# A change to a kernel

A Trainium2 kernel in raw Bass. Each change is traced through the code before it is run; then its result is given, and at the end why.

## The inputs

The reference program's inputs, by name, type and shape:

~~~text
x: float32 [512, 512]
src: int32 [8704]
dst: int32 [8704]
edge_type_4: int32 [8704]
edge_weight: float32 [8704]
L0_gnn_Wqkv: float32 [1536, 512]
L0_gnn_bqkv: float32 [1536]
L0_gnn_Wo: float32 [512, 512]
L0_gnn_bo: float32 [512]
L0_gnn_W1: float32 [512, 512]
L0_gnn_b1: float32 [512]
L0_gnn_g1: float32 [512]
L0_gnn_beta1: float32 [512]
L0_gnn_g2: float32 [512]
L0_gnn_beta2: float32 [512]
L1_gnn_W: float32 [512, 512]
L1_gnn_b: float32 [512]
L2_gnn_self_W: float32 [512, 512]
L2_gnn_self_b: float32 [512]
L2_gnn_rel_W: float32 [4, 512, 512]
L2_gnn_rel_b: float32 [4, 512]
L2_gnn_ln1_w: float32 [512]
L2_gnn_ln1_b: float32 [512]
L2_gnn_W1: float32 [512, 1024]
L2_gnn_b1: float32 [1024]
L2_gnn_W2: float32 [1024, 512]
L2_gnn_b2: float32 [512]
L2_gnn_ln2_w: float32 [512]
L2_gnn_ln2_b: float32 [512]
L3_gnn_Wq: float32 [512, 512]
L3_gnn_Wk: float32 [512, 512]
L3_gnn_Wv: float32 [512, 512]
L3_gnn_Wo: float32 [512, 512]
L3_gnn_ln1_g: float32 [512]
L3_gnn_ln1_b: float32 [512]
L3_gnn_ln2_g: float32 [512]
L3_gnn_ln2_b: float32 [512]
L3_gnn_W1: float32 [512, 256]
L3_gnn_b1: float32 [256]
L3_gnn_W2: float32 [256, 512]
L3_gnn_b2: float32 [512]
~~~

## The kernel

This version passes the check below. Parts that the changes do not touch are left out, as marked.

~~~python
from contextlib import ExitStack
import numpy as np
import concourse.bass as bass
from concourse import mybir
F32, F32R = mybir.dt.float32, mybir.dt.float32r
F16, BF16 = mybir.dt.float16, mybir.dt.bfloat16
I32, U32, I16 = mybir.dt.int32, mybir.dt.uint32, mybir.dt.int16
ALU = mybir.AluOpType
ACT = mybir.ActivationFunctionType
AX_X = mybir.AxisListType.X
P = 128
N = 512
D = 512
T = N // P
K = D // P
E = 8704
CHUNKS = E // P
WINDOW = 3
GROUP = 4
CELLS = N * N
HEADS = 8
HD = D // HEADS
ITEMS = HEADS * T
RING = 4
TBLOCKS = CHUNKS // RING
CBLOCKS = (8, 9)
FIRST_PLACED = 2
BASE = 4736.0
MIDDLE = 2304.0
ROUND = 12582912.0
MASK = 1e9
OUT_OF_RANGE = float(2 ** 20)
EPS = 1e-5
WSLOTS = 3
SP = 6
assert E == CHUNKS * P and sum(CBLOCKS) == TBLOCKS and max(CBLOCKS) * RING * P <= 2 * MIDDLE < BASE
assert MIDDLE * (BASE + 1.0) < 2 ** 24 and MIDDLE * (BASE + 1.0) == 18 * (124 * 4736 + 4 * 4768)
assert RING == GROUP and CBLOCKS[1] == 9
WEIGHTS = ([("w0_q", K, D), ("w0_k", K, D), ("w0_v", K, D), ("w0_o", K, D), ("w0_1", K, D), ("w1", K, D), ("w2_self", K, D)]
           + [(f"w2_rel{r}", K, D) for r in range(4)]
           + [("w2_1a", K, D), ("w2_1b", K, D), ("w2_2a", K, D), ("w2_2b", K, D)]
           + [("w3_v", K, D), ("w3_q", K, D), ("w3_k", K, D), ("w3_o", K, D), ("w3_1", K, D // 2), ("w3_2", K // 2, D)])
W = {name: n for n, (name, _, _) in enumerate(WEIGHTS)}
QUARTERS = [(n, k) for n, (name, ks, _) in enumerate(WEIGHTS) for k in range(ks) if name != "w0_k"]
def psum_plan():
    plan, used = {}, [0] * 8
    def use(name, bank):
        plan[name] = (bank, used[bank])
        used[bank] += 1
    def attention(a):
        for m in range(ITEMS):
            use(("score", a, m), m % 4)
            use(("probT", a, m), 4 + m % 2)
        for p in range(HEADS // 2):
            use(("mix", a, p), 6 + p % 2)
    def tiles(name, first, n=4):
        for i in range(n):
            use((name, i), first + i % 4)
# ... lines 59 to 90 left out
PLAN = psum_plan()
PAIR = 2 * T
def item(m):
    p, i, e = m // PAIR, m % PAIR // 2, m % 2
    return p, i, e, 2 * p + e
W_LAST = {"w0_q": ("q0", 3), "w0_k": ("k0", 3), "w0_v": ("v0", 3), "w0_o": ("o0", 3), "w0_1": ("f0", 3), "w1": ("g1", 3),
          "w2_self": ("self2", 3), **{f"w2_rel{r}": ("msg", r, 3) for r in range(4)}, "w2_1a": ("hid2", 3), "w2_1b": ("hid2", 7), "w2_2a": ("f2", 3), "w2_2b": ("f2", 3),
          "w3_q": ("q3", 3), "w3_k": ("k3", 3), "w3_v": ("v3", 3), "w3_o": ("o3", 3), "w3_1": ("hid3", 1), "w3_2": ("f3", 3)}
def build(nc, x0, x0t, edges, edge_rows, edge_w, weights, rows_of, cols_of, rel_b, ident_d, iota_d, later_d, out):
    keys_dram = nc.dram_tensor("edge_keys", (1, E), F32, kind="Internal").ap()
    bias_dram = nc.dram_tensor("edge_bias", (CELLS, 1), F32, kind="Internal").ap()
    by_tile = lambda d: d.rearrange("(i p n) o -> p i (n o)", i=T, p=P)
    with ExitStack() as ctx:
        def sb(name, shape, dt):
            return ctx.enter_context(nc.sbuf_tensor(name, shape, dt))
        def region(*phases):
            made = {}
            for phase in phases[:-1]:
                with ExitStack() as c:
                    for name, shape, dt in phase:
                        made[name] = c.enter_context(nc.sbuf_tensor(name, shape, dt))
            for name, shape, dt in phases[-1]:
                made[name] = sb(name, shape, dt)
            return made
        def sem(name):
            return ctx.enter_context(nc.semaphore(name))
        bank = [ctx.enter_context(nc.psum_tensor(f"bank{b}", [P, 512], F32)) for b in range(8)]
        ident = sb("ident", [P, P], F32)
        iota = sb("iota", [P, 2 * N], F16)
        const = sb("const", [P, 4], F32)
        ef = sb("ef", [P, 3, CHUNKS], F32)
# ... lines 122 to 125 left out
        high_pair = sb("high_pair", [P, CHUNKS], F32)
        pair_dst = sb("pair_dst", [P, CHUNKS], F32)
        digit = sb("digit", [P, CHUNKS], F32)
        cell_at = sb("cell_at", [P, CHUNKS], U32)
        cols = sb("cols", [P, 18], F32)
        total_z = sb("total_z", [P, 40], F32)
# ... lines 132 to 136 left out
        peak = sb("peak", [P, 2 * ITEMS], F32)
        total = sb("total", [P, 2 * ITEMS], F32)
        scale = sb("scale", [P, 2 * ITEMS], F32)
        deg = sb("deg", [P, 6, T], F32)
        ones = sb("ones", [P, P], F32R)
        wh = [sb(f"wh{s}", [P, K, D], F32R) for s in range(WSLOTS)]
        wl = [sb(f"wl{s}", [P, K, D], F32R) for s in range(WSLOTS)]
        wraw = sb("wraw", [P, 3, D], F32)
        nbias = sb("nbias", [P, T, N], F32)
        xh = region([("keyb", [P, E + (WINDOW - 1) * P], F32)],
                    [("gap7", [P, 24 * 256], F32), ("ql", [P, K, N], F32R)],
                    [("counts", [P, 2, 2, T, N], I16), ("x", [P, T, D], F32), ("h", [P, T, D], F32),
                     ("rel_rows", [P, D], F32), ("deg_rows", [P, N], F32)])
        keyb, counts, x, h, rel_rows, deg_rows, ql = (xh[k] for k in ("keyb", "counts", "x", "h", "rel_rows", "deg_rows", "ql"))
        yk = region([("kl", [P, K, N], F32R)], [("y", [P, T, D], F32)])
        kl, y = yk["kl"], yk["y"]
        th = sb("th", [P, K, N], F32R)
# ... lines 154 to 156 left out
        second = sb("second", [P, 1], F32)
        ab = region([("ei", [P, 3, CHUNKS], I32), ("er", [CHUNKS, 2, P], I32), ("row_key", [CHUNKS, P], F32),
                     ("minus", [P, P], BF16), ("offset", [P, N], BF16)],
                    [("gap4", [P, 8 * 256], F32), ("whole", [P, 2, N], F32), ("rows", [P, D], F32), ("gap5", [P, 2 * 256], F32), ("counts0", [P, 2, 2, T, N], I16)],
                    [("rowh1", [P, T, D], F32R), ("rowl1", [P, T, D], F32R)],
                    [("rel_add", [P, 4, D], F32), ("gap6", [P, 8 * 256], F32), ("counth", [P, T, N], F32R), ("countl", [P, T, N], F32R)],
                    [("gap", [P, 24 * 256], F32), ("hidden", [P, 4, N], F32)],
                    [("qh", [P, K, N], F32R), ("kh", [P, K, N], F32R), ("v", [P, T, D], F32), ("sp", [P, 4, N], F32)])
        cc = region([("hot", [P, RING, 3, N], BF16), ("packed", [P, 8, N], F32), ("later", [P, WINDOW * P], F16), ("eq", [P, GROUP, WINDOW * P], F16)],
                    [("call", [P, T, N], F32), ("cph", [P, T, N], F32R), ("cpl", [P, T, N], F32R), ("waste", [P, N], F32)],
                    [("gap3", [P, T, N], F32), ("call2", [P, T, N], F32)],
                    [("hidh", [P, 8, N], F32R), ("hidl", [P, 8, N], F32R)],
                    [("msgh", [P, 2, T, D], F32R), ("msgl", [P, 2, T, D], F32R)],
                    [("probT", [P, 4, T, N], F32)])
        hidden, rows, whole, counts0, minus, offset = (ab[k] for k in ("hidden", "rows", "whole", "counts0", "minus", "offset"))
        waste = {False: cc["waste"], True: ab["gap"][:, 0:N]}
        qh, kh, v = (ab[k] for k in ("qh", "kh", "v"))
        sp = [ab["sp"][:, n, :] for n in range(4)] + [rel_rows, deg_rows]
        rowh1, rowl1, rel_add, counth, countl = (ab[k] for k in ("rowh1", "rowl1", "rel_add", "counth", "countl"))
        hot, packed, call, call2, cph, cpl = (cc[k] for k in ("hot", "packed", "call", "call2", "cph", "cpl"))
        later, eq = cc["later"], cc["eq"]
        ei, er, row_key = ab["ei"], ab["er"], ab["row_key"]
        msgh, msgl, hidh, hidl, probT = (cc[k] for k in ("msgh", "msgl", "hidh", "hidl", "probT"))
        full = [sem(f"full{b}") for b in range(8)]
        free = [sem(f"free{b}") for b in range(8)]
        s = {n: sem(n) for n in (
            "ld_edge", "ld_rows", "ld_ew", "ld_iota", "ld_later", "ld_ident", "ld_xt", "ld_x", "ld_w0", "ld_w1", "ld_w2", "cast0", "cast1", "w_low", "ld_rel", "ld_cols",
            "dve_chain", "act_chain", "pool_chain", "ld_k", "k_high", "k_low", "row_keys", "keys_stored", "dups", "placed", "dups_done", "w_high",
            "centre_set", "hot_ready", "hot_used1", "hot_used2",
            "x_high", "x_low", "res_ready", "rows_clear", "ld_bias", "add2_ready", "bias_init", "bias_cleared", "bias_loaded",
            "hi_ready", "unpacked", "q_high", "k_high2", "q_ready", "k_ready", "v_ready", "exped", "inverse", "scaled",
# ... lines 188 to 197 left out
        def wait_full(eng, name):
            b, n = PLAN[name]
            eng.wait_ge(full[b], n + 1)
        def wait_freed(eng, name):
            b, n = PLAN[name]
            eng.wait_ge(free[b], n + 1)
        def frees(ins, name):
            ins.then_inc(free[PLAN[name][0]], 1)
            return ins
        def ps(name):
            return bank[PLAN[name][0]]
        def chainer(eng, semaphore):
            count = [0]
            def link(ins):
                count[0] += 1
                ins.then_inc(semaphore, 1)
                eng.wait_ge(semaphore, count[0])
            return link
        block = ctx.enter_context(nc.Block())
        def piece(n, k):
            name, _, width = WEIGHTS[n]
            return weights[name][k * P:(k + 1) * P, :]
        @block.sync
        def _(sp_):
            eng = sp_
            eng.dma_start(er[:], edge_rows.rearrange("a c p -> c a p")).then_inc(s["ld_rows"], 16)
            eng.dma_start(ei[:], edges.rearrange("a p c -> p a c")).then_inc(s["ld_edge"], 16)
            eng.dma_start(iota[:], iota_d.to_broadcast([P, 2 * N])).then_inc(s["ld_iota"], 16)
            eng.dma_start(later[:], later_d).then_inc(s["ld_later"], 16)
            eng.dma_start(ew[:], edge_w).then_inc(s["ld_ew"], 16)
            eng.dma_start(y[:], x0t.rearrange("(k p) n -> p k n", p=P)).then_inc(s["ld_xt"], 16)
            def raw(q):
                n, k = QUARTERS[q]
                if q >= 3:
                    eng.wait_ge(s["w_low"], q - 2)
                width = WEIGHTS[n][2]
                eng.dma_start(wraw[:, q % 3, 0:width], piece(n, k)).then_inc(s[f"ld_w{q % 3}"], 16)
# ... lines 235 to 263 left out
        def _(pool):
            link = chainer(pool, s["pool_chain"])
            def cast(n):
                name, ks, width = WEIGHTS[n]
                if n >= WSLOTS:
                    before = WEIGHTS[n - WSLOTS][0]
                    wait_full(pool, W_LAST[before])
                pool.dma_start(wh[n % WSLOTS][:, 0:ks, 0:width], weights[name].rearrange("(k p) d -> p k d", p=P)).then_inc(s[f"cast{n % 2}"], 16)
            def low(n, parts=None):
                _, ks, width = WEIGHTS[n]
                if n >= 3:
                    pool.wait_ge(s[f"cast{n % 2}"], 16 * (n // 2 - (0 if n % 2 else 1)))
                for k in range(ks) if parts is None else parts:
                    q = QUARTERS.index((n, k))
                    pool.wait_ge(s[f"ld_w{q % 3}"], 16 * (q // 3 + 1))
                    if n < 3:
                        pool.wait_ge(s["w_high"], q + 1)
                    pool.tensor_tensor(wl[n % WSLOTS][:, k, 0:width], wraw[:, q % 3, 0:width], wh[n % WSLOTS][:, k, 0:width],
                                       ALU.subtract).then_inc(s["w_low"], 1)
# ... lines 283 to 287 left out
            def scale_rows(a, base, mask, work):
                for m in range(ITEMS):
                    p, i, e, hd = item(m)
                    c = base + m
                    pool.wait_ge(s["inverse"], c + 1)
                    pool.tensor_scalar(sp[m % SP][:], sp[m % SP][:], scale[:, c:c + 1], 1.0 if mask is None else mask(i), ALU.mult, ALU.mult)\
                        .then_inc(s["scaled"], 1)
                    if m in work:
                        low(*work[m])
            def next_residual(a, slot):
                wait_full(pool, ("score", a, ITEMS - 1))
                for i in range(T):
                    pool.tensor_tensor(y[:, i, :], x[:, i, :], par[:, slot, :], ALU.add).then_inc(s["res_ready"], 1)
# ... lines 301 to 310 left out
            pool.wait_ge(s["bias_cleared"], 16)
            for c in range(CHUNKS):
                if c % GROUP == 0:
                    pool.wait_ge(s["placed"], c // GROUP + 1)
                if c >= WINDOW:
                    pool.wait_ge(scattered[c % WINDOW], 16 * (c // WINDOW))
                pool.indirect_dma_start(out=bias_dram, out_offset=bass.IndirectOffsetOnAxis(ap=cell_at[:, c:c + 1], axis=0),
                                        in_=ewn[:, c:c + 1], in_offset=None,
                                        bounds_check=CELLS - 1, oob_is_err=False).then_inc(scattered[c % WINDOW], 16)
            for k in range(WINDOW):
                pool.wait_ge(scattered[k], 16 * len(range(k, CHUNKS, WINDOW)))
            pool.dma_start(nbias[:], by_tile(bias_dram)).then_inc(s["bias_loaded"], 16)
            low(2)
            cast(3)
            low(3)
            cast(4)
            cast(5)
            scale_rows(0, 0, None, {4 + 3 * j: (n, [f]) for j, (n, f) in enumerate((n, f) for n in (4, 5) for f in range(K))})
            pool.wait_ge(s["ld_x"], 16)
# ... lines 330 to 380 left out
        def _(pe):
            def begin(name):
                b, n = PLAN[name]
                if n:
                    pe.wait_ge(free[b], n)
            def finish(mm, name):
                mm.then_inc(full[PLAN[name][0]], 1)
            def bias(name, n):
                begin(name)
                row = slice(32 * n, 32 * n + 2)
                pe.matmul(ps(name)[:], ones[row, :], add2[row, :], start=True, stop=False)
            def product(name, left, right, ks=K, start=True, stop=True, ready=None):
                for k in range(ks):
                    if ready is not None:
                        ready(k)
                    (ah, al), (bh, bl) = left(k), right(k)
                    pe.matmul(ps(name)[:], al, bh, start=start and k == 0, stop=False)
                    pe.matmul(ps(name)[:], ah, bl, start=False, stop=False)
                    mm = pe.matmul(ps(name)[:], ah, bh, start=False, stop=stop and k == ks - 1)
                return mm
            def w_ready(n):
                pe.wait_ge(s["w_low"], QUARTERS.index((n, WEIGHTS[n][1] - 1)) + 1)
            def w_tile(n, c=None):
                def get(k):
                    cut = slice(0, WEIGHTS[n][2]) if c is None else slice(c * P, (c + 1) * P)
                    return wh[n % WSLOTS][:, k, cut], wl[n % WSLOTS][:, k, cut]
                return get
            def t_tile(i=None):
                cut = slice(0, N) if i is None else slice(i * P, (i + 1) * P)
                return lambda k: (th[:, k, cut], tl[:, k, cut])
            def chunk(c, total_c, sweep, slot, names, last):
                pe.wait_ge(s["hot_ready"], total_c)
                for n, name in enumerate(names):
                    i, kind = n % T, n // T
                    mm = pe.matmul(ps(name)[:], hot[:, slot, 0, i * P:(i + 1) * P], hot[:, slot, 1 + kind, :],
                                   start=False, stop=last, skip_group_check=True)
                    if last:
                        finish(mm, name)
                if not last:
                    mm.then_inc(s[f"hot_used{sweep}"], 1)
            def sweep(w, blocks, before, names):
                for name in names:
                    begin(name)
                    pe.matmul(ps(name)[:], minus[:], offset[:], start=True, stop=False, skip_group_check=True)
                for slot in range(RING):
                    chunk(slot, before + slot + 1, w, slot, names, False)
                with pe.Fori(1, blocks - 1) as b:
                    for slot in range(RING):
                        chunk(None, b * RING + (before + slot + 1), w, slot, names, False)
                for slot in range(RING):
                    c = (blocks - 1) * RING + slot
                    chunk(c, before + c + 1, w, slot, names, slot == RING - 1)
            def columns(name, w, ready, ks=K, n=K):
                if w != W["w0_k"]:
                    w_ready(w)
                ready(0)
                for f in range(n):
                    begin((name, f))
                    finish(product((name, f), w_tile(w, f), t_tile(), ks), (name, f))
            def rows(name, w, ready, ks=K):
                w_ready(w)
                for i in range(T):
                    ready(i)
                    begin((name, i))
                    finish(product((name, i), t_tile(i), w_tile(w), ks), (name, i))
            def row_tile(name, i, w, add, ready):
                bias((name, i), add)
                finish(product((name, i), t_tile(i), w_tile(w), K, start=False, ready=ready), (name, i))
            def turn(t, src, ln, i):
                pe.wait_ge(normed[ln], i + 1)
                begin((f"turn{t}", i))
                for f in range(K):
                    mm = pe.transpose(ps((f"turn{t}", i))[:, f * P:(f + 1) * P], src[:, i, f * P:(f + 1) * P], ident[:])
                finish(mm, (f"turn{t}", i))
            def turned(t, i):
                return lambda k: wait_freed(pe, (f"turn{t}", i)) if k == 0 else None
            def mixed(a, i):
                return lambda k: wait_freed(pe, ("mix", a, k)) if i == 0 else None
            def attention(a, base):
# ... lines 460 to 462 left out
                for q in range(ITEMS // 2 + 5):
# ... lines 464 to 485 left out
                    for p, j in quarters:
# ... lines 487 to 493 left out
                        for e in range(2):
                            hd = 2 * p + e
                            mm = pe.matmul(ps(name)[HD * e:HD * e + HD, :], v[:, j, hd * HD:(hd + 1) * HD],
                                           probT[:, hd % 4, j, :], start=j == 0, stop=j == T - 1, skip_group_check=True)
                        if j == T - 1:
                            finish(mm, name)
            pe.wait_ge(s["centre_set"], 3)
            before = 0
            for c in range(2):
                sweep(1 + c, CBLOCKS[c], before, [("counts", c, b) for b in range(8)])
                before += CBLOCKS[c] * RING
            columns("q0", 0, lambda i: pe.wait_ge(s["x_low"], K))
            columns("k0", 1, lambda i: pe.wait_ge(s["k_low"], K))
            rows("v0", 2, lambda i: None)
            pe.wait_ge(s["ld_ident"], 16)
            attention(0, 0)
            pe.wait_ge(s["add2_ready"], 2)
# ... lines 511 to 515 left out
            for i in range(T):
                begin(("countsT", i))
                pe.wait_ge(s["call_ready"], T)
                for j in range(T):
                    mm = pe.transpose(ps(("countsT", i))[:, j * P:(j + 1) * P], call[:, j, i * P:(i + 1) * P], ident[:])
                finish(mm, ("countsT", i))
            w_ready(4)
# ... lines 523 to 527 left out
            row_tile("f0", 3, 4, 1, turned(0, 3))
            def by_source(names, rowh, rowl, high, low, count, ready):
                for k in range(T):
                    ready(k)
                    for f in range(K):
                        if k == 0:
                            begin(names[f])
                        cut = slice(f * P, (f + 1) * P)
                        pe.matmul(ps(names[f])[:], rowl[:, k, cut], high[:, k, :], start=k == 0, stop=False)
                        pe.matmul(ps(names[f])[:], rowh[:, k, cut], low[:, k, :], start=False, stop=False)
                        mm = pe.matmul(ps(names[f])[:], rowh[:, k, cut], high[:, k, :], start=False, stop=k == T - 1)
                        if k == T - 1:
                            finish(mm, names[f])
# ... lines 541 to 548 left out
            def message(r, i):
                name = ("msg", r, i)
                begin(name)
                mm = product(name, t_tile(i), w_tile(7 + r))
                finish(mm, name)
            def gather(r, k, tiles, last=False):
                pe.wait_ge(s["msgl_ready"], T * r + k + 1)
                pe.wait_ge(s["countl_ready"], T * r + k + 1)
                for i in tiles:
                    name = ("agg2", i)
                    if r == 0 and k == 0:
                        begin(name)
                    cut = slice(i * P, (i + 1) * P)
                    pe.matmul(ps(name)[:], countl[:, k, cut], msgh[:, r % 2, k, :], start=r == 0 and k == 0, stop=False)
                    pe.matmul(ps(name)[:], counth[:, k, cut], msgl[:, r % 2, k, :], start=False, stop=False)
                    mm = pe.matmul(ps(name)[:], counth[:, k, cut], msgh[:, r % 2, k, :], start=False, stop=last)
                return mm
# ... lines 566 to 634 left out
        def _(act):
            link = chainer(act, s["act_chain"])
            def load_par(slot, name):
                act.dma_start(par[:, slot, :], rows_of[name].to_broadcast([P, D])).then_inc(ld_par[slot], 16)
            def high(name, dst, semaphore):
                wait_full(act, name)
                act.copy(dst, ps(name)[:]).then_inc(semaphore, 1)
            def turned(t, i):
                wait_full(act, (f"turn{t}", i))
                act.copy(th[:, :, i * P:(i + 1) * P], ps((f"turn{t}", i))[:].rearrange("p (f n) -> p f n", f=K)).then_inc(s["th_ready"], 1)
            def roots_next():
                act.activation(square[:, 39:40], const[:, 0:1], ACT.Sqrt)
            def deviation(L, i, t):
                c = 4 * L + i
                act.wait_ge(summed[L], i + 1)
                link(act.activation(waste[L > 3][:], t, ACT.Square, bias=neg[:, c:c + 1], accum_out=square[:, c:c + 1]))
                act.activation(std[:, c:c + 1], square[:, c:c + 1], ACT.Sqrt, bias=const[:, 0:1], scale=1 / D).then_inc(dev[L], 1)
            def normalise(L, i):
                c = 4 * L + i
                act.wait_ge(shifted[L], i + 1)
                act.activation(x[:, i, :], h[:, i, :], ACT.Identity, bias=shift[:, c:c + 1], scale=rstd[:, c:c + 1]).then_inc(normed[L], 1)
                act.wait_ge(normed[L], i + 1)
# ... lines 657 to 676 left out
            def mixed(a, p):
                high(("mix", a, p), th[:, p, :], s["th_ready"])
# ... lines 679 to 687 left out
            def weight_high(q):
                n, k = QUARTERS[q]
                act.wait_ge(s[f"ld_w{q % 3}"], 16 * (q // 3 + 1))
                act.copy(wh[n][:, k, :], wraw[:, q % 3, :]).then_inc(s["w_high"], 1)
# ... lines 692 to 700 left out
            def nearest(source, slot, to):
                link(act.activation(whole[:, slot, :], source, ACT.Identity, bias=const[:, 1:2], scale=1 / BASE))
                act.activation(to, whole[:, slot, :], ACT.Identity, bias=const[:, 2:3]).then_inc(s["hi_ready"], 1)
            for i in range(T):
                wait_full(act, ("counts", 0, i))
                frees(act.copy(packed[:, i, :], ps(("counts", 0, i))[:]), ("counts", 0, i))
            for i in range(T):
                for pair in range(2):
                    wait_freed(act, ("counts", 0, 4 * pair + i))
                    nearest(packed[:, 4 * pair + i, :], pair, counts0[:, pair, 1, i, :])
            act.wait_ge(s["unpacked"], 8)
            for b in range(8):
                wait_full(act, ("counts", 1, b))
                if b >= 4:
                    act.wait_ge(s["unpacked"], 8 + b - 3)
                nearest(ps(("counts", 1, b))[:], b % 2, packed[:, b % 4, :])
# ... lines 717 to 748 left out
            def scaled_rows(i):
                normalise(2, i)
                act.activation(rowh1[:, i, :], x[:, i, :], ACT.Identity, scale=deg[:, 3, i:i + 1]).then_inc(s["rowh_ready"], 1)
# ... lines 752 to 768 left out
            def count_high(r, i):
                if r:
                    act.wait_ge(s["msg_used"], T * (r - 1) + i + 1)
                act.copy(counth[:, i, :], counts[:, r // 2, r % 2, i, :]).then_inc(s["counth_ready"], 1)
            def message_high(r, i):
                if r >= 2:
                    act.wait_ge(s["msg_used"], T * (r - 2) + i + 1)
                act.wait_ge(s["msg_added"], T * r + i + 1)
                high(("msg", r, i), msgh[:, r % 2, i, :], s["msgh_ready"])
# ... lines 778 to 856 left out
        def _(dve):
            link = chainer(dve, s["dve_chain"])
            def low(name, dst, highs, count):
                dve.wait_ge(highs, count)
                frees(dve.tensor_tensor(dst[0], ps(name)[:] if dst[2] is None else dst[2](ps(name)[:]), dst[1], ALU.subtract), name)
            def turned(t, i):
                cut = slice(i * P, (i + 1) * P)
                low((f"turn{t}", i), (tl[:, :, cut], th[:, :, cut], lambda a: a.rearrange("p (f n) -> p f n", f=K)),
                    s["th_ready"], (4, 12, 16, 20, 28)[t] + i + 1)
            def sum_done(L, i):
                c = 4 * L + i
                dve.tensor_scalar(neg[:, c:c + 1], total_z[:, c:c + 1], -1 / D, None, ALU.mult).then_inc(summed[L], 1)
            def centre(L, i, name, other, gain=1.0):
                c = 4 * L + i
                wait_full(dve, name)
                frees(dve.scalar_tensor_tensor(out=h[:, i, :], in0=ps(name)[:], scalar=gain, in1=other, op0=ALU.mult, op1=ALU.add,
                                               accum_out=total_z[:, c:c + 1]), name)
                wait_freed(dve, name)
                sum_done(L, i)
            def reciprocal_of(L, i):
                c = 4 * L + i
                dve.wait_ge(dev[L], i + 1)
                link(dve.reciprocal(rstd[:, c:c + 1], std[:, c:c + 1]))
                return neg[:, c:c + 1], rstd[:, c:c + 1]
            def affine(L, i, gain, add):
                nm, r = reciprocal_of(L, i)
                link(dve.scalar_tensor_tensor(out=h[:, i, :], in0=h[:, i, :], scalar=nm, in1=par[:, gain, :], op0=ALU.add, op1=ALU.mult))
                dve.scalar_tensor_tensor(out=h[:, i, :], in0=h[:, i, :], scalar=r, in1=par[:, add, :], op0=ALU.mult, op1=ALU.add)\
                    .then_inc(normed[L], 1)
            def affine_and_add(L, i, gain):
                nm, r = reciprocal_of(L, i)
                c = 4 * (L + 1) + i
                link(dve.scalar_tensor_tensor(out=h[:, i, :], in0=h[:, i, :], scalar=nm, in1=par[:, gain, :], op0=ALU.add, op1=ALU.mult))
                link(dve.scalar_tensor_tensor(out=h[:, i, :], in0=h[:, i, :], scalar=r, in1=y[:, i, :], op0=ALU.mult, op1=ALU.add,
                                              accum_out=total_z[:, c:c + 1]))
                sum_done(L + 1, i)
            def shift_of(L, i):
                c = 4 * L + i
                nm, r = reciprocal_of(L, i)
                dve.tensor_tensor(shift[:, c:c + 1], nm, r, ALU.mult).then_inc(shifted[L], 1)
            def standard(L, i):
                nm, r = reciprocal_of(L, i)
                dve.tensor_scalar(x[:, i, :], h[:, i, :], nm, r, ALU.add, ALU.mult).then_inc(normed[L], 1)
# ... lines 900 to 906 left out
            link(dve.tensor_scalar(high_pair[:], typ, 2.0, None, ALU.is_ge))
            link(dve.scalar_tensor_tensor(out=pair_dst[:], in0=high_pair[:], scalar=float(N), in1=dst, op0=ALU.mult, op1=ALU.add))
            link(dve.scalar_tensor_tensor(out=digit[:], in0=high_pair[:], scalar=-2.0, in1=typ, op0=ALU.mult, op1=ALU.add))
            link(dve.tensor_scalar(digit[:], digit[:], BASE - 1.0, 1.0, ALU.mult, ALU.add))
            def later_same(c, k):
                return dve.scalar_tensor_tensor(out=eq[:, k, :], in0=keyb[:, bass.ds(c * P, WINDOW * P)], scalar=key[:, bass.ds(c, 1)],
                                                in1=later[:], op0=ALU.is_equal, op1=ALU.mult, accum_out=dup[:, bass.ds(c, 1)])
            def mark(c, k):
                ins = later_same(c + k, k)
                if k == GROUP - 1:
                    ins.then_inc(s["dups"], 1)
            def settle(c, group):
                dve.wait_ge(s["dups"], group + 1)
                dve.scalar_tensor_tensor(out=cell_at[:, bass.ds(c, GROUP)], in0=dup[:, bass.ds(c, GROUP)], scalar=OUT_OF_RANGE,
                                         in1=key[:, bass.ds(c, GROUP)], op0=ALU.mult, op1=ALU.add).then_inc(s["placed"], 1)
            def build_chunk(j, slot):
                dve.tensor_scalar(hot[:, slot, 0, :], iota[:, 0:N], ef[:, 0, bass.ds(j, 1)], None, ALU.is_equal)
                dve.tensor_scalar(hot[:, slot, 1:3, :].rearrange("p a n -> p (a n)"), iota[:], pair_dst[:, bass.ds(j, 1)],
                                  digit[:, bass.ds(j, 1)], ALU.is_equal, ALU.mult).then_inc(s["hot_ready"], 1)
            def build_and_place(sweep, at, first, c, group):
                for slot in range(RING - 1):
                    dve.wait_ge(s[f"hot_used{sweep}"], at + (slot - RING + 1))
                    build_chunk(at + (first + slot), slot)
                    mark(c, slot)
                mark(c, RING - 1)
                dve.wait_ge(s[f"hot_used{sweep}"], at)
                build_chunk(at + (first + RING - 1), RING - 1)
                settle(c, group)
            dve.wait_ge(s["ld_iota"], 16)
            for slot in range(RING):
                build_chunk(slot, slot)
            for n, value in enumerate((EPS, ROUND, -ROUND)):
                link(dve.memset(const[:, n:n + 1], value))
            dve.sem_inc(s["const_ready"], 1)
            link(dve.tensor_scalar(ones[:], iota[:, 0:P], 0.0, 1.0, ALU.mult, ALU.add))
            link(dve.memset(keyb[:, E:], -1.0))
            dve.wait_ge(s["ld_ew"], 16)
            link(dve.tensor_scalar(ewn[:], ew[:], 8.0, None, ALU.mult))
            for block in range(1, FIRST_PLACED):
                for slot in range(RING):
                    j = block * RING + slot
                    dve.wait_ge(s["hot_used1"], j - RING + 1)
                    build_chunk(j, slot)
            dve.wait_ge(s["ld_later"], 16)
            dve.wait_ge(ld_keys[0], 16)
            dve.wait_ge(ld_keys[1], 16)
            with dve.Fori(FIRST_PLACED, CBLOCKS[0]) as b:
                build_and_place(1, b * RING, 0, b * RING + (-FIRST_PLACED * RING), b + (-FIRST_PLACED))
            before, behind = CBLOCKS[0] * RING, (CBLOCKS[0] - FIRST_PLACED) * RING
            dve.wait_ge(ld_keys[2], 16)
            dve.wait_ge(ld_keys[3], 16)
            for slot in range(RING - 1):
                dve.wait_ge(s["hot_used1"], before - RING + slot + 1)
                build_chunk(before + slot, slot)
            for i in range(T):
                wait_full(dve, ("counts", 0, 4 + i))
                frees(dve.tensor_copy(packed[:, 4 + i, :], ps(("counts", 0, 4 + i))[:]), ("counts", 0, 4 + i))
            build_chunk(before + RING - 1, RING - 1)
            for k in range(GROUP):
                mark(behind, k)
            settle(behind, behind // GROUP)
            def rest_of(pair, tile, count):
                dve.wait_ge(s["hi_ready"], count)
                dve.scalar_tensor_tensor(out=counts0[:, pair, 0, tile, :], in0=counts0[:, pair, 1, tile, :], scalar=-BASE,
                                         in1=packed[:, 4 * pair:4 * pair + 4, :][:, tile, :], op0=ALU.mult, op1=ALU.add)\
                    .then_inc(s["unpacked"], 1)
            with dve.Fori(0, (CBLOCKS[1] - 1) // 2) as g:
                for odd in range(2):
                    at = g * (2 * RING) + (1 + odd) * RING
                    build_and_place(2, at, before, at + behind, g * 2 + (1 + odd + behind // GROUP))
                    rest_of(odd, g, g * 2 + (odd + 1))
            for c in range(behind + CBLOCKS[1] * RING, CHUNKS, GROUP):
                for k in range(GROUP):
                    mark(c, k)
                settle(c, c // GROUP)
            dve.sem_inc(s["dups_done"], 1)
            def bias_rows(raw, rows_, count):
                dve.tensor_copy(add2[rows_, :], raw).then_inc(s["add2_ready"], 1)
                dve.wait_ge(s["add2_ready"], count + 1)
                dve.scalar_tensor_tensor(out=add2[rows_, :], in0=add2[rows_, :].bitcast(F32), scalar=second[rows_, :], in1=raw, op0=ALU.mult,
                                         op1=ALU.add).then_inc(s["add2_ready"], 1)
            dve.wait_ge(s["ld_ident"], 16)
            link(dve.tensor_reduce(second[:], ident[:, 1::32], AX_X, ALU.add))
            link(dve.tensor_scalar(second[:], second[:], -1.0, None, ALU.mult))
            dve.wait_ge(s["ld_bias"], 64)
            bias_rows(rows[:], slice(0, P), 0)
            for f in range(K):
                dve.wait_ge(s["k_high"], f + 1)
                dve.tensor_tensor(wl[1][:, f, :], y[:, f, :], wh[1][:, f, :], ALU.subtract).then_inc(s["k_low"], 1)
            for b in range(8):
                pair, i, name = b // 4, b % 4, ("counts", 1, b)
                dve.wait_ge(s["hi_ready"], 8 + b + 1)
                up, rest = packed[:, b % 4, :], packed[:, 4 + b % 4, :]
                frees(dve.scalar_tensor_tensor(out=rest, in0=up, scalar=-BASE, in1=ps(name)[:], op0=ALU.mult, op1=ALU.add), name)
                dve.scalar_tensor_tensor(out=counts[:, pair, 1, i, :], in0=up, scalar=2 * MIDDLE, in1=counts0[:, pair, 1, i, :],
                                         op0=ALU.add, op1=ALU.add)
                wait_freed(dve, name)
                dve.scalar_tensor_tensor(out=counts[:, pair, 0, i, :], in0=rest, scalar=2 * MIDDLE, in1=counts0[:, pair, 0, i, :],
                                         op0=ALU.add, op1=ALU.add).then_inc(s["unpacked"], 1)
            def part_low(name, f, dst, top, add, highs, done):
                dve.wait_ge(highs, f + 1 if name[-1] == "0" else K + f + 1)
                frees(dve.scalar_tensor_tensor(out=dst[:, f, :], in0=ps((name, f))[:], scalar=add, in1=top[:, f, :], op0=ALU.add,
                                               op1=ALU.subtract), (name, f))
                wait_freed(dve, (name, f))
                dve.sem_inc(done, 1)
# ... lines 1012 to 1025 left out
                def peak_of(m):
                    name, c = ("score", a, m), base + m
                    wait_full(dve, name)
                    if m >= SP:
                        wait_full(dve, ("probT", a, m - SP))
                    frees(dve.tensor_tensor_reduce(sp[m % SP][:], ps(name)[:], nbias[:, item(m)[1], :], -HD ** -0.5, 3e38, ALU.add, ALU.min,
                                                   peak[:, c:c + 1]), name)
                def inverse_of(t):
                    c = base + t
                    dve.wait_ge(s["exped"], c + 1)
                    dve.reciprocal(scale[:, c:c + 1], total[:, c:c + 1]).then_inc(s["inverse"], 1)
# ... lines 1037 to 1060 left out
            def mixed(a, p):
                base = 0 if a == 0 else 24
                low(("mix", a, p), (tl[:, p, :], th[:, p, :], None), s["th_ready"], base + p + 1)
            def call_halves(i):
                dve.tensor_tensor(call[:, i, :], counts[:, 0, 0, i, :], counts[:, 0, 1, i, :], ALU.add)
                dve.tensor_tensor(call2[:, i, :], counts[:, 1, 0, i, :], counts[:, 1, 1, i, :], ALU.add).then_inc(s["call_halves"], 1)
            attention(0, 0)
            dve.wait_ge(s["ld_x"], 16)
# ... lines 1069 to 1090 left out
            def scaled_low(i):
                dve.wait_ge(s["rowh_ready"], i + 1)
                dve.scalar_tensor_tensor(out=rowl1[:, i, :], in0=x[:, i, :], scalar=deg[:, 3, i:i + 1], in1=rowh1[:, i, :],
                                         op0=ALU.mult, op1=ALU.subtract).then_inc(s["rowl_ready"], 1)
# ... lines 1095 to 1106 left out
            def count_low(r, i):
                dve.wait_ge(s["counth_ready"], T * r + i + 1)
                dve.tensor_tensor(countl[:, i, :], counts[:, r // 2, r % 2, i, :], counth[:, i, :], ALU.subtract)\
                    .then_inc(s["countl_ready"], 1)
            def message_add(r, i):
                name = ("msg", r, i)
                wait_full(dve, name)
                dve.tensor_tensor(ps(name)[:], ps(name)[:], rel_add[:, r, :], ALU.add).then_inc(s["msg_added"], 1)
            def message_low(r, i):
                name = ("msg", r, i)
                low(name, (msgl[:, r % 2, i, :], msgh[:, r % 2, i, :], None), s["msgh_ready"], T * r + i + 1)
                wait_freed(dve, name)
                dve.sem_inc(s["msgl_ready"], 1)
# ... lines 1120 to 1122 left out
            def relu_and_add(i):
                name, c = ("g1", i), 12 + i
                wait_full(dve, name)
                frees(dve.scalar_tensor_tensor(out=h[:, i, :], in0=ps(name)[:], scalar=deg[:, 3, i:i + 1], in1=par[:, 1, :],
                                               op0=ALU.mult, op1=ALU.add), name)
                wait_freed(dve, name)
                link(dve.scalar_tensor_tensor(out=h[:, i, :], in0=h[:, i, :], scalar=0.0, in1=x[:, i, :], op0=ALU.max, op1=ALU.add,
                                              accum_out=total_z[:, c:c + 1]))
                sum_done(3, i)
# ... lines 1132 to 1147 left out
            def self_and_add(i):
                wait_full(dve, ("self2", i))
                frees(dve.tensor_tensor(h[:, i, :], ps(("self2", i))[:], x[:, i, :], ALU.add), ("self2", i))
# ... lines 1151 to 1162 left out
            def mask_of(i):
                cut = slice(i * P, (i + 1) * P)
                link(dve.tensor_tensor(nbias[:, i, cut], nbias[:, i, cut], ident[:], ALU.subtract))
                dve.tensor_scalar(y[:, i, :], nbias[:, i, :], 1.0, None, ALU.max).then_inc(s["log_in"], 1)
                link(dve.tensor_scalar(nbias[:, i, :], nbias[:, i, :], 0.5, -8.0 * MASK, ALU.is_lt, ALU.mult))
            def mask_and_log(i):
                dve.wait_ge(s["log_ready"], i + 1)
                dve.scalar_tensor_tensor(out=nbias[:, i, :], in0=y[:, i, :], scalar=8.0, in1=nbias[:, i, :], op0=ALU.mult,
                                         op1=ALU.add).then_inc(s["bias3_ready"], 1)
# ... lines 1172 to 1194 left out
            turned(2, 3)
            def hid_low(f, count):
                dve.wait_ge(s["hidh_ready"], count)
                dve.tensor_tensor(hidl[:, f, :], hidden[:, f % 4, :], hidh[:, f, :], ALU.subtract).then_inc(s["hidl_ready"], 1)
            for f in range(8):
# ... lines 1200 to 1208 left out
            def value_rows(i):
                wait_full(dve, ("v3", i))
                frees(dve.tensor_copy(v[:, i, :], ps(("v3", i))[:]), ("v3", i))
                wait_freed(dve, ("v3", i))
                dve.sem_inc(s["v_ready"], 1)
# ... lines 1214 to 1251 left out
def kernel(**inputs):
# ... lines 1253 to 1256 left out
    def give(name, a):
        a = np.ascontiguousarray(a)
        arrays[name] = a
        return nc.dram_tensor(name, a.shape, mybir.dt.from_np(a.dtype), kind="ExternalInput").ap()
# ... lines 1261 to 1276 left out
    for n, half in enumerate("ab"):
# ... lines 1278 to 1294 left out
    out = nc.dram_tensor("result", (N, D), F32, kind="ExternalOutput").ap()
# ... lines 1296 to 1301 left out
~~~

## The check

Each version is built for the chip and then run in the instruction-level simulator with its race detector on. The run must end, and the outputs must be finite and agree with the reference within bounds. A version can fail by a data race, a semaphore race, a deadlock, NaN or inf, wrong values, a read of memory that it has not written, or a refusal by the build. The simulator fills memory that was never written with NaN and refuses most reads of bytes that still belong to an earlier tile.

## Change 1, to the kernel above

~~~diff
--- before.py
+++ after.py
@@ -21,10 +21,9 @@
 HEADS = 8
 HD = D // HEADS
 ITEMS = HEADS * T
-RING = 4
-TBLOCKS = CHUNKS // RING
-CBLOCKS = (8, 9)
-FIRST_PLACED = 2
+RING = 8
+SWEEPS = (32, 36)
+BEHIND = 2 * GROUP
 BASE = 4736.0
 MIDDLE = 2304.0
 ROUND = 12582912.0
@@ -33,9 +32,9 @@
 EPS = 1e-5
 WSLOTS = 3
 SP = 6
-assert E == CHUNKS * P and sum(CBLOCKS) == TBLOCKS and max(CBLOCKS) * RING * P <= 2 * MIDDLE < BASE
+assert E == CHUNKS * P and sum(SWEEPS) == CHUNKS and max(SWEEPS) * P <= 2 * MIDDLE < BASE
 assert MIDDLE * (BASE + 1.0) < 2 ** 24 and MIDDLE * (BASE + 1.0) == 18 * (124 * 4736 + 4 * 4768)
-assert RING == GROUP and CBLOCKS[1] == 9
+assert RING == 2 * GROUP == BEHIND and SWEEPS[0] % RING == 0 and SWEEPS[1] % RING == GROUP
 WEIGHTS = ([("w0_q", K, D), ("w0_k", K, D), ("w0_v", K, D), ("w0_o", K, D), ("w0_1", K, D), ("w1", K, D), ("w2_self", K, D)]
            + [(f"w2_rel{r}", K, D) for r in range(4)]
            + [("w2_1a", K, D), ("w2_1b", K, D), ("w2_2a", K, D), ("w2_2b", K, D)]
@@ -140,7 +139,8 @@
         deg = sb("deg", [P, 6, T], F32)
         ones = sb("ones", [P, P], F32R)
         wh = [sb(f"wh{s}", [P, K, D], F32R) for s in range(WSLOTS)]
-        wl = [sb(f"wl{s}", [P, K, D], F32R) for s in range(WSLOTS)]
+        lows = region([("hot_late", [P, RING // 2, 3, N], BF16)], [(f"wl{s}", [P, K, D], F32R) for s in range(1, WSLOTS)])
+        wl = [sb("wl0", [P, K, D], F32R)] + [lows[f"wl{s}"] for s in range(1, WSLOTS)]
         wraw = sb("wraw", [P, 3, D], F32)
         nbias = sb("nbias", [P, T, N], F32)
         xh = region([("keyb", [P, E + (WINDOW - 1) * P], F32)],
@@ -162,7 +162,7 @@
                     [("rel_add", [P, 4, D], F32), ("gap6", [P, 8 * 256], F32), ("counth", [P, T, N], F32R), ("countl", [P, T, N], F32R)],
                     [("gap", [P, 24 * 256], F32), ("hidden", [P, 4, N], F32)],
                     [("qh", [P, K, N], F32R), ("kh", [P, K, N], F32R), ("v", [P, T, D], F32), ("sp", [P, 4, N], F32)])
-        cc = region([("hot", [P, RING, 3, N], BF16), ("packed", [P, 8, N], F32), ("later", [P, WINDOW * P], F16), ("eq", [P, GROUP, WINDOW * P], F16)],
+        cc = region([("hot", [P, RING // 2, 3, N], BF16), ("packed", [P, 8, N], F32), ("later", [P, WINDOW * P], F16), ("eq", [P, GROUP, WINDOW * P], F16)],
                     [("call", [P, T, N], F32), ("cph", [P, T, N], F32R), ("cpl", [P, T, N], F32R), ("waste", [P, N], F32)],
                     [("gap3", [P, T, N], F32), ("call2", [P, T, N], F32)],
                     [("hidh", [P, 8, N], F32R), ("hidl", [P, 8, N], F32R)],
@@ -174,6 +174,7 @@
         sp = [ab["sp"][:, n, :] for n in range(4)] + [rel_rows, deg_rows]
         rowh1, rowl1, rel_add, counth, countl = (ab[k] for k in ("rowh1", "rowl1", "rel_add", "counth", "countl"))
         hot, packed, call, call2, cph, cpl = (cc[k] for k in ("hot", "packed", "call", "call2", "cph", "cpl"))
+        hot = [hot[:, n] for n in range(RING // 2)] + [lows["hot_late"][:, n] for n in range(RING // 2)]
         later, eq = cc["later"], cc["eq"]
         ei, er, row_key = ab["ei"], ab["er"], ab["row_key"]
         msgh, msgl, hidh, hidl, probT = (cc[k] for k in ("msgh", "msgl", "hidh", "hidl", "probT"))
@@ -320,6 +321,7 @@
             for k in range(WINDOW):
                 pool.wait_ge(scattered[k], 16 * len(range(k, CHUNKS, WINDOW)))
             pool.dma_start(nbias[:], by_tile(bias_dram)).then_inc(s["bias_loaded"], 16)
+            wait_full(pool, ("counts", 1, 7))
             low(2)
             cast(3)
             low(3)
@@ -412,24 +414,24 @@
                 pe.wait_ge(s["hot_ready"], total_c)
                 for n, name in enumerate(names):
                     i, kind = n % T, n // T
-                    mm = pe.matmul(ps(name)[:], hot[:, slot, 0, i * P:(i + 1) * P], hot[:, slot, 1 + kind, :],
+                    mm = pe.matmul(ps(name)[:], hot[slot][:, 0, i * P:(i + 1) * P], hot[slot][:, 1 + kind, :],
                                    start=False, stop=last, skip_group_check=True)
                     if last:
                         finish(mm, name)
                 if not last:
                     mm.then_inc(s[f"hot_used{sweep}"], 1)
-            def sweep(w, blocks, before, names):
+            def sweep(w, count, before, names):
                 for name in names:
                     begin(name)
                     pe.matmul(ps(name)[:], minus[:], offset[:], start=True, stop=False, skip_group_check=True)
                 for slot in range(RING):
                     chunk(slot, before + slot + 1, w, slot, names, False)
-                with pe.Fori(1, blocks - 1) as b:
+                whole_rings = (count - 1) // RING
+                with pe.Fori(1, whole_rings) as b:
                     for slot in range(RING):
                         chunk(None, b * RING + (before + slot + 1), w, slot, names, False)
-                for slot in range(RING):
-                    c = (blocks - 1) * RING + slot
-                    chunk(c, before + c + 1, w, slot, names, slot == RING - 1)
+                for c in range(whole_rings * RING, count):
+                    chunk(c, before + c + 1, w, c % RING, names, c == count - 1)
             def columns(name, w, ready, ks=K, n=K):
                 if w != W["w0_k"]:
                     w_ready(w)
@@ -500,8 +502,8 @@
             pe.wait_ge(s["centre_set"], 3)
             before = 0
             for c in range(2):
-                sweep(1 + c, CBLOCKS[c], before, [("counts", c, b) for b in range(8)])
-                before += CBLOCKS[c] * RING
+                sweep(1 + c, SWEEPS[c], before, [("counts", c, b) for b in range(8)])
+                before += SWEEPS[c]
             columns("q0", 0, lambda i: pe.wait_ge(s["x_low"], K))
             columns("k0", 1, lambda i: pe.wait_ge(s["k_low"], K))
             rows("v0", 2, lambda i: None)
@@ -920,20 +922,21 @@
                 dve.scalar_tensor_tensor(out=cell_at[:, bass.ds(c, GROUP)], in0=dup[:, bass.ds(c, GROUP)], scalar=OUT_OF_RANGE,
                                          in1=key[:, bass.ds(c, GROUP)], op0=ALU.mult, op1=ALU.add).then_inc(s["placed"], 1)
             def build_chunk(j, slot):
-                dve.tensor_scalar(hot[:, slot, 0, :], iota[:, 0:N], ef[:, 0, bass.ds(j, 1)], None, ALU.is_equal)
-                dve.tensor_scalar(hot[:, slot, 1:3, :].rearrange("p a n -> p (a n)"), iota[:], pair_dst[:, bass.ds(j, 1)],
+                dve.tensor_scalar(hot[slot][:, 0, :], iota[:, 0:N], ef[:, 0, bass.ds(j, 1)], None, ALU.is_equal)
+                dve.tensor_scalar(hot[slot][:, 1:3, :].rearrange("p a n -> p (a n)"), iota[:], pair_dst[:, bass.ds(j, 1)],
                                   digit[:, bass.ds(j, 1)], ALU.is_equal, ALU.mult).then_inc(s["hot_ready"], 1)
-            def build_and_place(sweep, at, first, c, group):
-                for slot in range(RING - 1):
-                    dve.wait_ge(s[f"hot_used{sweep}"], at + (slot - RING + 1))
-                    build_chunk(at + (first + slot), slot)
-                    mark(c, slot)
-                mark(c, RING - 1)
-                dve.wait_ge(s[f"hot_used{sweep}"], at)
-                build_chunk(at + (first + RING - 1), RING - 1)
+            def build_and_place(sweep, at, first, slots, c, group):
+                for n in range(GROUP):
+                    if n == GROUP - 1:
+                        mark(c, n)
+                    if sweep:
+                        dve.wait_ge(s[f"hot_used{sweep}"], at + (n - RING + 1))
+                    build_chunk(at + (first + n), slots + n)
+                    if n < GROUP - 1:
+                        mark(c, n)
                 settle(c, group)
             dve.wait_ge(s["ld_iota"], 16)
-            for slot in range(RING):
+            for slot in range(GROUP):
                 build_chunk(slot, slot)
             for n, value in enumerate((EPS, ROUND, -ROUND)):
                 link(dve.memset(const[:, n:n + 1], value))
@@ -942,26 +945,24 @@
             link(dve.memset(keyb[:, E:], -1.0))
             dve.wait_ge(s["ld_ew"], 16)
             link(dve.tensor_scalar(ewn[:], ew[:], 8.0, None, ALU.mult))
-            for block in range(1, FIRST_PLACED):
-                for slot in range(RING):
-                    j = block * RING + slot
-                    dve.wait_ge(s["hot_used1"], j - RING + 1)
-                    build_chunk(j, slot)
+            for slot in range(GROUP, RING):
+                build_chunk(slot, slot)
             dve.wait_ge(s["ld_later"], 16)
             dve.wait_ge(ld_keys[0], 16)
             dve.wait_ge(ld_keys[1], 16)
-            with dve.Fori(FIRST_PLACED, CBLOCKS[0]) as b:
-                build_and_place(1, b * RING, 0, b * RING + (-FIRST_PLACED * RING), b + (-FIRST_PLACED))
-            before, behind = CBLOCKS[0] * RING, (CBLOCKS[0] - FIRST_PLACED) * RING
+            with dve.Fori(1, SWEEPS[0] // RING) as b:
+                for half in range(2):
+                    at = b * RING + half * GROUP
+                    build_and_place(1, at, 0, half * GROUP, at + (-BEHIND), b * 2 + (half - BEHIND // GROUP))
+            before, behind = SWEEPS[0], SWEEPS[0] - BEHIND
             dve.wait_ge(ld_keys[2], 16)
             dve.wait_ge(ld_keys[3], 16)
-            for slot in range(RING - 1):
+            for slot in range(GROUP):
                 dve.wait_ge(s["hot_used1"], before - RING + slot + 1)
                 build_chunk(before + slot, slot)
             for i in range(T):
                 wait_full(dve, ("counts", 0, 4 + i))
                 frees(dve.tensor_copy(packed[:, 4 + i, :], ps(("counts", 0, 4 + i))[:]), ("counts", 0, 4 + i))
-            build_chunk(before + RING - 1, RING - 1)
             for k in range(GROUP):
                 mark(behind, k)
             settle(behind, behind // GROUP)
@@ -970,12 +971,18 @@
                 dve.scalar_tensor_tensor(out=counts0[:, pair, 0, tile, :], in0=counts0[:, pair, 1, tile, :], scalar=-BASE,
                                          in1=packed[:, 4 * pair:4 * pair + 4, :][:, tile, :], op0=ALU.mult, op1=ALU.add)\
                     .then_inc(s["unpacked"], 1)
-            with dve.Fori(0, (CBLOCKS[1] - 1) // 2) as g:
-                for odd in range(2):
-                    at = g * (2 * RING) + (1 + odd) * RING
-                    build_and_place(2, at, before, at + behind, g * 2 + (1 + odd + behind // GROUP))
-                    rest_of(odd, g, g * 2 + (odd + 1))
-            for c in range(behind + CBLOCKS[1] * RING, CHUNKS, GROUP):
+            group = behind // GROUP
+            build_and_place(0, GROUP, before, GROUP, GROUP + behind, 1 + group)
+            rest_of(0, 0, 1)
+            with dve.Fori(0, 3) as g:
+                for half in range(2):
+                    at = g * RING + (RING + half * GROUP)
+                    build_and_place(2, at, before, half * GROUP, at + behind, g * 2 + (2 + half + group))
+                    rest_of(1 - half, g + half, g * 2 + (2 + half))
+            at = SWEEPS[1] - GROUP
+            build_and_place(2, at, before, 0, at + behind, at // GROUP + group)
+            rest_of(1, 3, 8)
+            for c in range(behind + SWEEPS[1], CHUNKS, GROUP):
                 for k in range(GROUP):
                     mark(c, k)
                 settle(c, c // GROUP)
~~~

### Trace

1. Diff, in order.
 - Constants: `RING = 8`, `SWEEPS = (32, 36)`, `BEHIND = 8`, and the asserts.
 - `lows` region: `hot_late` is laid in the bytes that later become `wl1` and `wl2`.
 - `hot`: 4 slots in `cc` plus 4 in `hot_late`, now a list.
 - Pool: `wait_full(pool, ("counts", 1, 7))` before `low(2)`.
 - PE: `chunk` indexes `hot[slot]`; `sweep` takes a chunk count and gets a new tail.
 - DVE: `build_chunk`, `build_and_place`, the prologue, both `Fori` loops, the tail, and the values waited for on `hot_used1` and `hot_used2`.

2. Constants. 32 + 36 = 68 = CHUNKS. 36 * 128 = 4608 = 2 * 2304, so that assert holds. 8 == 2 * 4 == 8, 32 % 8 == 0 and 36 % 8 == 4 hold. `max(CBLOCKS) * RING * P` was also 9 * 4 * 128 = 4608. No surviving printed line uses `TBLOCKS`, `CBLOCKS` or `FIRST_PLACED`.

3. Space and layout. `hot_late` takes 4 * 3 * 512 * 2 = 12288 bytes per partition. `wl1` and `wl2` take 8192 each, so the region does not grow. Slot 4 lies on bytes 0..3071, slot 5 on 3072..6143, slot 6 on 6144..9215, slot 7 on 9216..12287. All of `wl1` and the first 4096 bytes of `wl2` are therefore shared. The `cc` part still has 4 slots, so `packed` and `eq` keep their places.

4. Operands. `hot[slot]` is a [P, 3, N] view; `hot[slot][:, 1:3, :]` flattens to 1024 elements, matching `iota`. PE reads BF16 from SBUF on both sides. The change of form leaves engine and memory alike.

5. PE sweep 1: `(32 - 1) // 8 = 3`. The prologue does chunks 0..7, `Fori(1, 3)` does 8..23, the tail 24..31 in slots 0..7. Sweep 2: 35 // 8 = 4, so prologue 0..7, loop 8..31, tail 32..35 in slots 0..3. Only the final chunk skips `hot_used`, so the counts reach 31 and 35.

6. DVE, sweep 1. Chunks 0..7 are built before any reuse. At b = 1, half = 0, `at = 8`: the waits are 1, 2, 3, 4 and chunks 8..11 go into slots 0..3; chunk 8 needs chunk 0 finished, which is value 1. At b = 2, half = 1, `at = 20`: waits 13..16, slots 4..7, placement 12..15, group 3. At b = 3, half = 1, `at = 28`: waits 21..24; chunk 31 replaces chunk 23 at value 24. Placement has then covered 0..23, groups 0..5, the same range that the old loop covered after `ld_keys[0]` and `ld_keys[1]`.

7. Crossing the sweeps. Chunks 32..35 wait for `hot_used1` 25..28 and use slots 0..3. Then `wait_full(dve, ("counts", 0, 4 + i))` runs through bank name 7. Could `build_and_place(0, 4, 32, 4, 28, 7)`, which waits for no `hot_used`, overwrite slots 4..7 while chunks 28..31 are read? The final sweep-1 matmul signals `("counts", 0, 7)`, and the Trainium skill's TensorE page states that matmuls complete in program order, so that wait closes it.

8. DVE, sweep 2. g = 0, half = 0: `at = 8`, waits 1..4, global chunks 40..43, groups start at 8. g = 1, half = 1: `at = 20`, waits 13..16, slots 4..7, group 11. g = 2, half = 1: `at = 28`, waits 21..24, group 13. The last call has `at = 32`, waits 25..28, slots 0..3, placement 56..59, group 14. The final loop takes 60 and 64 as groups 15 and 16, making 17. PE needs `hot_ready` up to 68: 36 before, 4, 24 and 4 give 68.

9. `rest_of` order: (0,0,1), then (1,0,2), (0,1,3), (1,1,4), (0,2,5), (1,2,6), (0,3,7), then (1,3,8). ACT runs `for i` outside `for pair`, so `hi_ready` counts name exactly those tiles. `unpacked` still reaches 8 before ACT's second-sweep `nearest` overwrites `packed`.

10. Pool and `wl2`. Does `low(2)` write slots 6 or 7 too early? `wait_full(pool, ("counts", 1, 7))` follows the last matmul of sweep 2, so no. Can this wait form a cycle? Sweep 2 needs builds and ACT's frees of sweep 1. `w_low` 5 and up, which only `low(2)` and later calls can give, was already behind all of `placed`, and the last groups follow `hi_ready` from ACT and `hot_used2`. Nothing printed needed by sweep 2 hangs on `low(2)`, so no cycle is seen.

11. `wl1` has a different writer. `QUARTERS` excludes `w0_k`, so pool's `low` does not write `wl1` for `w0_k`. DVE does: `dve.wait_ge(s["k_high"], f + 1)` and `dve.tensor_tensor(wl[1][:, f, :], y[:, f, :], wh[1][:, f, :], ALU.subtract)`. For f = 0 the bytes are 0..2047 of the region, inside slot 4; f = 1 lies in slots 4 and 5; f = 2 in slot 5; f = 3 is 6144..8191, in slot 6.
 Which PE reads are last there? Local chunks 28, 29 and 30 of sweep 2, in slots 4, 5 and 6, finishing at `hot_used2` 29, 30 and 31. The largest value DVE waited for is 28 (step 8, n = 3). So chunks 28..30 are unordered against these writes by `hot_used2`.

12. Could another wait close it? `rest_of(1, 3, 8)` waits for `hi_ready` 8, which comes from sweep 1. The two `settle` calls wait for DVE's own `dups`, the eight `mark` calls for nothing. `wait_full` on `("counts", 1, b)` is not executed by DVE before this loop; the following loop waits for `hi_ready` 8 + b + 1, which would imply it, but comes after the writes.
 Does `k_high` imply the end of sweep 2? Its increment is left out. It cannot come on ACT after the `counts 1` loop: that loop at b = 4 waits for `unpacked` 9, which DVE gives only after the `k_high` waits. If on ACT before the `counts 0` copies, it cannot depend on sweep 2, whose `begin` needs those frees.
 `ld_ident` and `ld_bias` are loads whose issue is left out. Their destinations, `ident` and `rows`, are not in this region, so nothing printed makes them follow PE.

13. Before the change, `wl1` had its own bytes, and this DVE write needed no wait on PE's hot reads. Pool received a new wait; DVE's writer of the other half did not. DVE's earlier `hot_late` writes precede on its own queue, but that orders nothing against PE. Even if PE usually finishes in time, separate engines order only through semaphores, as the Trainium skill's architecture page says.

14. Weighing. Ring counts, slots, placements and `rest_of` agree, and pool's `wl2` is closed by `wait_full`. The remaining fault is DVE writing `wl[1]` over hot slots 4..6 with only `hot_used2 >= 28` observed, while PE may still read chunks 28..30. Only an unseen gate on `ld_ident`, `ld_bias` or the source of `k_high` would order it. The forecast is a data race.

Verdict before the run: it fails with a data race (chance of passing: 24 in 100).

### Result

The version failed with a data race.

~~~text
RaceCondition: Single-core race (core 0)
WRITE(wl1) without proper synchronization with prior op READ(hot_late) which is PE instruction #500, but this WRITE is only synchronized with PE instructions through #496.
Prior Instruction I-1360 :  PE Matmult out=[dt.float32@bank3_set:[[512, 128], [1, 512]]] in=[dt.bfloat16@hot_late_set+512:[[6144, 128], [1, 512]], dt.bfloat16@hot_late_set+384:[[6144, 128], [1, 128]]] start_tensor_calc=False stop_tensor_calc=False tile_size=(128, 128) tile_position=(0, 0) 
Current Instruction I-5228 : DVE TensorTensor wait:S[k_high]>=1 out=[dt.float32r@wl1_set:[[2048, 128], [1, 512]]] in=[dt.float32@y_set:[[2048, 128], [1, 512]], dt.float32r@wh1_set:[[2048, 128], [1, 512]]] op=AluOpType.subtract  update:S[k_low]++1
~~~

## Trying a fix

Steps 11 to 13 found this fault. DVE I-5228 is the `f = 0` write of `wl1`; `hot_used2` 28 covers PE through #496, while #500 (I-1360) is the fourth matmul of local chunk 28, reading `hot_late` slot 4. DVE must wait for sweep 2's final matmul.

~~~diff
--- before.py
+++ after.py
@@ -998,4 +998,5 @@
             dve.wait_ge(s["ld_bias"], 64)
             bias_rows(rows[:], slice(0, P), 0)
+            wait_full(dve, ("counts", 1, 7))
             for f in range(K):
                 dve.wait_ge(s["k_high"], f + 1)
~~~

The last sweep-2 matmul signals `("counts", 1, 7)`, and matmuls complete in order, so all four `wl1` writes follow the reads of slots 4 to 6. DVE has already given all 68 `hot_ready` increments and its sweep-1 frees, so sweep 2 can finish without the waiting code; a cycle is unlikely. Pool already guards `wl2`. The remaining risk is a second race or semaphore fault in rewritten loops that this message hid. Chance of passing: 87 in 100.

The patched version passed the check.

The run confirms that a DVE wait before the `wl[1]` writes cures the fault, and that the waits on `("counts", 1, 7)` in Pool and DVE cause no deadlock in the simulator; the patched version was not run on a chip. "DVE must wait for sweep 2's final matmul" is too strong: `hot_used2` 31 covers the last overlapped read, chunk 30. The patch gives up overlap of these writes with local chunks 31 to 35.

## Why change 1 failed

The rule comes from the layout and the code: DVE may overwrite bytes that PE reads only after a wait covering that read. In the original kernel `wl1` had its own bytes, which protected this write.

A chip could be harmed too: the Trainium skill's architecture page says engines synchronize only through semaphores and calls unsynced access to the same memory a real hazard. Timing might hide it; not run.

The trace in hindsight. Step 11 decided the case and holds: it set the overlapped slots of `wl1` against the largest `hot_used2` value that DVE waits for. Step 12 rested on left-out lines for `k_high`, `ld_ident` and `ld_bias`; the message settles that none of them orders PE's later reads before the reported write. Step 10's finding of no cycle with `wait_full` was open after the failing run, which stopped on the race; the patched version keeps that wait and passed. No second fault showed.

To carry over. When a buffer is laid over bytes that another tensor takes later, list every engine that writes the later tensor, DVE's special case for `w0_k` included, and check that some wait of each writer, direct or through another semaphore, covers the last read of every overlapped slot before the write.
